# A change to a kernel

A Trainium2 kernel in raw Bass. Each change is traced through the code before it is run; then its result is given, and at the end why.

## The inputs

From the reference program:

~~~python
kernel_name = 'mk_metaformer_d1_conv_nchw256_r2_97c587'
~~~

The reference program's inputs, by name, type and shape:

~~~text
x: float32 [8, 128, 32, 32]
L0_conv_wq: float32 [256, 128, 1, 1]
L0_conv_wk: float32 [256, 128, 3, 3]
L0_conv_wv: float32 [256, 128, 3, 3]
L0_conv_mix: float32 [8, 8]
L0_conv_wo: float32 [256, 256, 1, 1]
L0_conv_bo: float32 [256]
L0_ffn_Wr: float32 [128, 8]
L0_ffn_br: float32 [8]
L0_ffn_ln_g: float32 [8, 128]
L0_ffn_ln_b: float32 [8, 128]
L0_ffn_W1: float32 [8, 128, 512]
L0_ffn_b1: float32 [8, 512]
L0_ffn_W2: float32 [8, 512, 128]
L0_ffn_b2: float32 [8, 128]
~~~

## The kernel

This version passes the check below. Parts that the changes do not touch are left out, as marked.

~~~python
import numpy as np
import concourse.bass as bass
from concourse import mybir
from contextlib import ExitStack
B, C, IMG = 8, 128, 32
TOK = IMG * IMG
HEADS, DH = 8, 32
INNER = HEADS * DH
TAPS = 9
HALFW = IMG // 2
WINO = (1, 2, 0, 3)
EXP, HID = 8, 512
SCALE = DH ** -0.5
P = 128
NB = 512
QC = 4
QT = TOK // QC
KC = TOK // P
UNITS = HEADS * QC
MROW = 3 * DH
VW = INNER + 2
HK = HID // P
NTOK = B * TOK
ROW = C + 2
WROW = (2 * HID + HK, 2 * HID + 1)
NT = 2 * NTOK // NB + EXP - 1
NFULL = 2 * (B - 1) * TOK // NB - EXP + 1
NREST = NT - NFULL
NROWS = EXP * NTOK + 8 * NB
FILL = KC * P
MW = (KC + 1) * EXP
NRK = 53
XR = 6
YR = 5
# ... lines 35 to 41 stand in the diff
    if isinstance(count, int) and count <= 0:
        return
    eng.wait_ge(sem, count)
def build(nc, x, wq, wk, wv, mix, wo, bo, wr, br, ln_g, ln_b, w1, b1, w2, b2,
          pos2, rot_cos, rot_sin, rank, out):
    f32, f32r, i32, ui32 = mybir.dt.float32, mybir.dt.float32r, mybir.dt.int32, mybir.dt.uint32
    ALU, ACT, AX = mybir.AluOpType, mybir.ActivationFunctionType, mybir.AxisListType.X
    x_d = x.rearrange("b c h w -> b c (h w)")
    out_d = out.rearrange("b c h w -> b c (h w)")
    mid_d = nc.dram_tensor("mid", (B, C, TOK), f32, kind="Internal").ap()
    rows_d = nc.dram_tensor("rows", (NROWS, ROW), f32, kind="Internal").ap()
    stk_d = nc.dram_tensor("stk", (4, 2, P, TOK), f32, kind="Internal").ap()
    yrows_d = nc.dram_tensor("yrows", (2 * NTOK, C), f32, kind="Internal").ap()
    wall_d = [nc.dram_tensor(f"wall{i}", (EXP, P, WROW[i]), f32, kind="Internal").ap() for i in range(2)]
    def f(ap):
        return ap.bitcast(f32)
    def bc(ap, shape):
        return ap.to_broadcast(shape)
    ctx = ExitStack()
    with ctx:
        attn = ExitStack()
        def sem(name):
            return ctx.enter_context(nc.semaphore(name))
        def keep(name, shape, dt):
            return ctx.enter_context(nc.sbuf_tensor(name, shape, dt))
        def a_sb(name, shape, dt):
            return attn.enter_context(nc.sbuf_tensor(name, shape, dt))
        def under(name, shape):
            with ExitStack() as early:
                return early.enter_context(nc.sbuf_tensor(name, shape, f32))
        PV = [ctx.enter_context(nc.psum_tensor(f"PV{i}", [P, NB], f32)) for i in range(2)]
        ST = [ctx.enter_context(nc.psum_tensor(f"ST{i}", [P, 2 * NB], f32)) for i in range(2)]
        MX = ctx.enter_context(nc.psum_tensor("MX", [P, 2 * NB], f32))
        def conv_bank(g):
            return ST[g % 4 // 2][:, g % 2 * NB:(g % 2 + 1) * NB]
        ident = keep("ident", [P, P], f32)
        mean_w = keep("mean_w", [P, P], f32)
        mean_c = keep("mean_c", [P, 2], f32)
        ones_row = keep("ones_row", [1, P], f32)
        vec_row = keep("vec_row", [EXP, 3, C], f32)
        b1_row = keep("b1_row", [EXP * HK, P], f32)
        wr_sb = keep("wr_sb", [C, EXP], f32)
        wr_c = keep("wr_c", [C, EXP], f32)
        br_row = keep("br_row", [1, EXP], f32)
# ... lines 86 to 107 left out
        run = keep("run", [P, EXP], f32)
# ... lines 109 to 113 left out
        xt = xr[1][:, :, :].rearrange("p a b -> p (a b)")[:, 0:TOK]
        wch = a_sb("wch", [P, 2, 3, 4, INNER], f32r)
        wcl = a_sb("wcl", [P, 2, 3, 4, INNER], f32r)
        kst = [a_sb(f"kst{i}", [MROW + 1, TOK], f32r) for i in range(2)]
        qst = [a_sb(f"qst{i}", [MROW + 1, TOK], f32r) for i in range(2)]
# ... lines 119 to 121 left out
        lnb = under("lnb", [P, 2, TOK])
        ln_s, ln_x = lnb[:, 0, :], lnb[:, 1, :]
        xh = a_sb("xh", [P, TOK], f32r)
        xl = a_sb("xl", [P, TOK], f32r)
        wqh = a_sb("wqh", [P, INNER], f32r)
        wql = a_sb("wql", [P, INNER], f32r)
        cos_sb = a_sb("cos_sb", [P, TOK], f32)
        sin_sb = a_sb("sin_sb", [P, TOK], f32)
        pos_sb = a_sb("pos_sb", [P, TOK], f32)
# ... lines 131 to 138 left out
        woh = a_sb("woh", [P, 2, 2 * C], f32r)
        wol = a_sb("wol", [P, 2, 2 * C], f32r)
        acc = a_sb("acc", [P, KC, INNER], f32)
        xg = a_sb("xg", [P, TOK], f32)
# ... lines 143 to 145 left out
        eg = tmp[:, :, :].rearrange("p a b -> p (a b)")
        rs = a_sb("rs", [P, 3, KC], f32)
        rl = a_sb("rl", [P, 2], f32)
        mix_sb = a_sb("mix_sb", [P, HEADS * HEADS], f32)
        bo_sb = a_sb("bo_sb", [P, 2], f32)
        hbo = a_sb("hbo", [P, 1], f32)
        RAWC = C * TAPS
        raw_c = [[raw1[:, 0:RAWC], raw1[:, RAWC:2 * RAWC]], [raw1[:, 2 * RAWC:3 * RAWC], raw2[:, 0:RAWC]]]
        raw_q = [raw2[:, RAWC + oc * C:RAWC + (oc + 1) * C] for oc in range(2)]
        raw_o = [raw2[:, RAWC + 2 * C + oc * INNER:RAWC + 2 * C + (oc + 1) * INNER] for oc in range(2)]
        outer = [raw2[:, 2 * RAWC + i * 3 * P:2 * RAWC + (i + 1) * 3 * P].rearrange("p (y c) -> p y c", y=3) for i in range(4)]
        middle = [E32[:, i // 2, i % 2 * 3 * P:(i % 2 + 1) * 3 * P].rearrange("p (y c) -> p y c", y=3) for i in range(4)]
        mixed = [(acc if i < 2 else raw3)[:, :, :].rearrange("p a b -> p (a b)")[:, i % 2 * 6 * P:(i % 2 + 1) * 6 * P]
                 .rearrange("p (s y c) -> p s y c", s=2, y=3) for i in range(4)]
        u32 = rt[:, :, :, :].rearrange("p a b c -> p (a b) c")
        rot_a = [E32[:, i, 0:NB] for i in range(2)]
        rot_s = [E32[:, i, NB:2 * NB] for i in range(2)]
        vt = [a_sb(f"vt{i}", [P, NB], f32) for i in range(2)]
        mix_row = vt[1][0:1, 0:HEADS * HEADS]
        oh = Eh[:, 1, 0:4, :].rearrange("p a b -> p (a b)").rearrange("p (c t) -> p c t", c=2)
        ol = El[:, 1, 0:4, :].rearrange("p a b -> p (a b)").rearrange("p (c t) -> p c t", c=2)
        oh2 = Eh[:, 0, 0:4, :].rearrange("p a b -> p (a b)").rearrange("p (c t) -> p c t", c=2)
        ol2 = El[:, 0, 0:4, :].rearrange("p a b -> p (a b)").rearrange("p (c t) -> p c t", c=2)
        attn_end = attn.pop_all()
        attn_end.close()
        cnt, tiles, cum, drop, cap = (keep(n, [P, EXP], f32) for n in ("cnt", "tiles", "cum", "drop", "cap"))
        used = keep("used", [P, EXP + 1], f32)
        jb = keep("jb", [P, NREST], f32)
        cmp = keep("cmp", [P, EXP, 2 * EXP], f32)
        cml = keep("cml", [P, EXP, EXP], f32)
        ge = keep("ge", [P, NFULL, EXP], f32)
        gd = keep("gd", [P, NFULL, EXP], f32)
        e_f = keep("e_f", [P, NFULL], f32)
        r_f = keep("r_f", [P, NFULL], f32)
        e_list = keep("e_list", [P, NT], i32)
        r_list = keep("r_list", [P, NT], i32)
        wt = [[keep(f"wt{i}{par}", [P, WROW[i]], f32r) for par in range(2)] for i in range(2)]
        xrow = [keep(f"xrow{i}", [P, 4, ROW], f32) for i in range(XR)]
        idx = [keep(f"idx{i}", [P, 4], ui32) for i in range(XR)]
        xnh = [keep(f"xnh{i}", [P, NB], f32r) for i in range(2)]
        xnl = [keep(f"xnl{i}", [P, NB], f32r) for i in range(2)]
        h32 = keep("h32", [P, 2, HK, NB], f32)
        hh = keep("hh", [P, 2, HK, NB], f32r)
# ... lines 189 to 196 stand in the diff
        Y, YT = PV[0][:, :], PV[1][:, :]
        XT = [MX[:, i * NB:(i + 1) * NB] for i in range(2)]
        TX, CB = XT
        s_const = sem("s_const")
        s_ones = sem("s_ones")
        s_negid = sem("s_negid")
        s_wload = sem("s_wload")
        s_tload = sem("s_tload")
        s_wT = sem("s_wT")
        s_wThi = sem("s_wThi")
        s_wTlo = sem("s_wTlo")
        s_mixp = sem("s_mixp")
        s_mix = sem("s_mix")
        s_xt = sem("s_xt")
        s_mean = sem("s_mean")
        s_cent = sem("s_cent")
        s_sq = sem("s_sq")
        s_var = sem("s_var")
        s_rsq = sem("s_rsq")
        s_rstd = sem("s_rstd")
        s_rbc = sem("s_rbc")
        s_xn = sem("s_xn")
        s_xhi = sem("s_xhi")
        s_xin = sem("s_xin")
        s_wa, s_wb, s_wtr = sem("s_wa"), sem("s_wb"), sem("s_wtr")
        s_u = sem("s_u")
        s_uhi = sem("s_uhi")
        s_uin = sem("s_uin")
        s_mc = sem("s_mc")
        s_ms = sem("s_ms")
        s_eo = sem("s_eo")
        s_sd = [sem(f"s_sd{i}") for i in range(2)]
        s_cv = sem("s_cv")
        s_rot = sem("s_rot")
        s_rf = sem("s_rf")
        s_rr = sem("s_rr")
        s_rhi = sem("s_rhi")
        s_rlo = sem("s_rlo")
        s_stk = [sem(f"s_stk{i}") for i in range(2)]
        s_vhi = sem("s_vhi")
        s_vlo = sem("s_vlo")
        s_mx = sem("s_mx")
        s_red = sem("s_red")
# ... lines 240 to 260 left out
        s_rx = sem("s_rx")
        s_rt = sem("s_rt")
        s_xr = sem("s_xr")
        s_lg = sem("s_lg")
        s_rk = sem("s_rk")
        s_fac = sem("s_fac")
        s_nx = sem("s_nx")
        s_rd = sem("s_rd")
        s_re = sem("s_re")
        s_mk = sem("s_mk")
        s_px = sem("s_px")
        s_pr = sem("s_pr")
        s_slot = sem("s_slot")
        s_xc = sem("s_xc")
        s_sc = [sem(f"s_sc{i}") for i in range(2)]
        t_vec = sem("t_vec")
        t_col = sem("t_col")
        t_colv = sem("t_colv")
        t_lnb = sem("t_lnb")
        t_raw = sem("t_raw")
        t_b1 = sem("t_b1")
        t_wst = sem("t_wst")
        t_wo = sem("t_wo")
        t_rx = sem("t_rx")
        t_xr = sem("t_xr")
        t_whi = sem("t_whi")
        t_wlo = sem("t_wlo")
        t_cst = sem("t_cst")
        t_lk = sem("t_lk")
        t_list = sem("t_list")
        t_x = [sem(f"t_x{i}") for i in range(XR)]
        t_w = [[sem(f"t_w{i}{par}") for par in range(2)] for i in range(2)]
        t_xt = sem("t_xt")
        t_xnh, t_xnl = sem("t_xnh"), sem("t_xnl")
        t_h = sem("t_h")
        t_gl = sem("t_gl")
        t_hh = sem("t_hh")
        t_hh1 = sem("t_hh1")
        t_hl = sem("t_hl")
        t_y = sem("t_y")
        t_ye = sem("t_ye")
        t_yt = sem("t_yt")
        t_yw = sem("t_yw")
# ... lines 304 to 313 stand in the diff
        def last_split(hf):
            return (oh2, ol2) if hf == 1 else (oh, ol)
        def table(t, g):
            if g < 4:
                return t[:, g % 2 * NB:(g % 2 + 1) * NB]
            return t[:, :].rearrange("p (t two) -> p two t", two=2)[:, g % 2, :]
        block = ctx.enter_context(nc.Block())
        @block.sync
        def _(sp):
            sp.dma_start(xt, x_d[0, :, :]).then_inc(s_xt, 16)
            for w, d in enumerate((wk, wv)):
                for oc in range(2):
                    sp.dma_start(raw_c[w][oc], d.rearrange("o c y x -> o (c y x)")[oc * P:(oc + 1) * P, :]).then_inc(s_wload, 16)
            for oc in range(2):
                sp.dma_start(raw_q[oc], wq.rearrange("o c y x -> o (c y x)")[oc * P:(oc + 1) * P, :]).then_inc(s_wload, 16)
                sp.dma_start(raw_o[oc], wo.rearrange("o c y x -> o (c y x)")[oc * P:(oc + 1) * P, :]).then_inc(s_wload, 16)
            sp.dma_start(pos_sb[:, :], pos2).then_inc(s_tload, 16)
            sp.dma_start(cos_sb[:, :], rot_cos).then_inc(s_tload, 16)
            sp.dma_start(sin_sb[:, :], rot_sin).then_inc(s_tload, 16)
            sp.dma_start(mix_row[:, :], mix.rearrange("h g -> (h g)").rearrange("(a n) -> a n", a=1)).then_inc(s_tload, 16)
            sp.dma_start(bo_sb[:, :], bo.rearrange("(a p) -> p a", p=P), allow_slow_non_contiguous=True).then_inc(s_tload, 16)
            sp.dma_start(vec_row[:, 0, :], ln_g).then_inc(t_vec, 16)
            sp.dma_start(vec_row[:, 1, :], ln_b).then_inc(t_vec, 16)
            sp.dma_start(b1_row[:, :], b1.rearrange("e (k p) -> (e k) p", p=P)).then_inc(t_vec, 16)
            sp.dma_start(vec_row[:, 2, :], b2).then_inc(t_vec, 16)
            sp.dma_start(wr_sb[:, :], wr).then_inc(t_vec, 16)
            sp.dma_start(br_row[:, :], br.rearrange("(a n) -> a n", a=1)).then_inc(t_vec, 16)
            sp.dma_start(rank_row[:, :], rank).then_inc(t_vec, 16)
            def stacks(b, h):
                par, c, r = h % 2, h // 4, h % 4 * DH
                if h > 0:
                    wait(sp, s_st, b * 64 + 8 * h - 8)
                for row, part in enumerate((2, 3, 2)):
                    sp.dma_start(f(kst[par][row * DH:(row + 1) * DH, :]), stk_d[part, c, r:r + DH, :]).then_inc(s_stk[par], 16)
                for row, part in enumerate((0, 0, 1)):
                    sp.dma_start(f(qst[par][row * DH:(row + 1) * DH, :]), stk_d[part, c, r:r + DH, :]).then_inc(s_stk[par], 16)
            def spill(b, g):
                kind, c, hf = g // 4, g % 4 // 2, g % 2
                wait(sp, s_rlo, b * 8 + g + 1)
                sp.dma_start(stk_d[2 * kind:2 * kind + 2, c, :, hf * NB:(hf + 1) * NB].rearrange("a p t -> p a t"),
                             rt[:, g % 2, :, :]).then_inc(s_sd[g % 2], 16)
            def spilled(b, groups):
                there = b * 64 + 16 * groups
# ... lines 357 to 367 left out
            def raw_weights(w):
                for i in range(2):
                    e = 2 * w + i
                    sp.dma_start(rt[:, i, 0, :], w1[e, :, :]).then_inc(t_raw, 16)
                    sp.dma_start(rt[:, i, 1, :].rearrange("p (k d) -> p k d", d=C),
# ... lines 373 to 418 left out
                batch(b)
            wait(sp, s_cv, 20 * B)
            def load_x(j):
                wait(sp, t_yw, j - XR + 1)
                wait(sp, t_ix, j - XR + 1)
                r = sp.value_load(r_list[0:1, j:j + 1], min_val=0, max_val=NROWS - NB)
                sp.dma_start(xrow[j % XR][:, :, :].rearrange("p i c -> p (i c)"),
                             rows_d[bass.ds(r, NB), :].rearrange("(p i) c -> p (i c)", i=4)).then_inc(t_x[j % XR], 16)
            def load_w(i, j):
                e = sp.value_load(e_list[0:1, j:j + 1], min_val=0, max_val=EXP - 1)
                sp.dma_start(f(wt[i][j % 2][:, :]), wall_d[i][bass.ds(e, 1), :, :].rearrange("a p w -> p (a w)")
                             ).then_inc(t_w[i][j % 2], 16)
            def load_mid(i):
                half = slice(i % 2 * NB, (i % 2 + 1) * NB)
                sp.dma_start(mid_sb[:, i // 2, half], mid_d[i // 2, :, half]).then_inc(t_mid, 16)
            wait(sp, t_list, 2)
            wait(sp, t_wst, 16 * (8 * EXP // 2 + 2))
            for j in range(2):
                load_w(0, j)
            load_w(1, 0)
            for i in range(2):
                wait(sp, s_sc[i], 16 * KC * (B - 1))
            for j in range(XR - 2):
                load_x(j)
            for j in range(NT):
                if j == NFULL - XR + 2:
                    wait(sp, t_list, 4)
                if j + 2 < NT:
                    wait(sp, t_gl, 4 * j + 4)
                    load_w(0, j + 2)
                ahead = j + XR - 2
                if ahead < NFULL or NFULL + 1 < ahead < NT:
                    load_x(ahead)
                if ahead == NFULL + 1:
                    for i in range(2):
                        wait(sp, s_sc[i], 16 * KC * B)
                    for i in range(2):
                        load_x(NFULL + i)
                if j + 1 < NT:
                    wait(sp, t_ye, j)
                    load_w(1, j + 1)
                if j == 6:
                    store_mid(B - 1, 2 * B - 1)
# ... lines 462 to 488 stand in the diff
            pool.wait_ge(s_const, 1)
            nc.gpsimd.affine_select(out=ident[:, :], in_=ident[:, :], compare_op=ALU.not_equal, fill=1.0,
                                    base=0, pattern=[[-1, P]], channel_multiplier=1).then_inc(s_const, 1)
            nc.gpsimd.memset(mean_w[:, :], 1.0 / C).then_inc(s_const, 1)
            nc.gpsimd.memset(mean_c[:, :], 1.0 / C).then_inc(s_const, 1)
            nc.gpsimd.memset(ones_row[:, :], 1.0).then_inc(s_const, 1)
            for t in (uh, ul):
                for at in (0, HALFW + NB):
                    nc.gpsimd.memset(f(t[:, :, at:at + HALFW]), 0.0)
            nc.gpsimd.memset(f(ones_sq[:, :]), 1.0).then_inc(s_const, 1)
            nc.gpsimd.memset(f(vh[:, :, INNER:VW]), 1.0).then_inc(s_const, 1)
            nc.gpsimd.memset(tmp[:, :, :], 0.0).then_inc(s_acc, 2)
            nc.gpsimd.memset(f(mask[:, :]), 0.0).then_inc(s_const, 1)
            nc.gpsimd.memset(f(xr[0][:, :, :]), 0.0).then_inc(s_const, 1)
            nc.gpsimd.memset(vt[0][:, 0:P], 1.0).then_inc(s_const, 1)
            pool.wait_ge(s_const, 10)
            nc.gpsimd.affine_select(out=vt[0][:, 0:P], in_=vt[0][:, 0:P], compare_op=ALU.is_gt, fill=0.0,
                                    base=0, pattern=[[1, P]], channel_multiplier=-1).then_inc(s_tri, 1)
            nc.gpsimd.iota(code[:, :, :], [[-NTOK, 2], [-P, KC]], base=2 * NTOK, channel_multiplier=-1,
                           allow_small_or_imprecise_dtypes=True).then_inc(s_tri, 1)
            nc.gpsimd.iota(ebase[:, :], [[NTOK, EXP]], base=0, channel_multiplier=0,
                           allow_small_or_imprecise_dtypes=True).then_inc(s_tri, 1)
            nc.gpsimd.iota(thr[:, :], [[NB, 2 * EXP]], base=0, channel_multiplier=0,
                           allow_small_or_imprecise_dtypes=True).then_inc(t_cst, 1)
            nc.gpsimd.iota(jt[:, :], [[1, NFULL]], base=0, channel_multiplier=0,
                           allow_small_or_imprecise_dtypes=True).then_inc(t_cst, 1)
            nc.gpsimd.memset(ltri[:, :, :], 1.0).then_inc(t_cst, 1)
            pool.wait_ge(t_cst, 3)
            nc.gpsimd.affine_select(out=ltri[:, :, :], in_=ltri[:, :, :], compare_op=ALU.is_ge, fill=0.0,
                                    base=0, pattern=[[1, EXP], [-1, EXP]], channel_multiplier=0).then_inc(t_cst, 1)
            def outer_sums():
                pool.wait_ge(s_wload, 16 * 8)
                for i in range(4):
                    g = raw_c[i // 2][i % 2].rearrange("o (c y x) -> o y x c", y=3, x=3)
                    nc.gpsimd.tensor_tensor(outer[i], g[:, :, 0, :], g[:, :, 2, :], ALU.add).then_inc(s_wa, 1)
            def mix_input(n):
                even, odd = (ln_x.rearrange("p (y x two) -> p two y x", y=IMG, two=2)[:, i, :, :] for i in range(2))
                u = [u32[:, i, :].rearrange("p (y x) -> p y x", x=HALFW) for i in range(4)]
                last = HALFW - 1
                pool.wait_ge(s_xn, n * 3 + 3)
                w = n - 1 - WPREP
                if 0 <= w < EXP // 2:
                    pool.wait_ge(t_wlo, 4 * w + 4)
# ... lines 532 to 553 left out
            def row_pair(n):
                nc.gpsimd.tensor_copy(xr[1][:, :, 0:C], xr[0][:, :, 0:C]).then_inc(s_xc, 1)
# ... lines 556 to 592 left out
            def index(j):
# ... lines 594 to 596 left out
                nc.gpsimd.tensor_scalar(idx[j % XR][:, :], xrow[j % XR][:, :, C], -1.0, float(2 * NTOK),
                                        ALU.mult, ALU.add).then_inc(t_ix, 1)
            def send(j):
                wait(pool, t_yw, j + 1)
                wait(pool, t_ix, j + 1)
                for i in range(4):
                    nc.gpsimd.indirect_dma_start(
                        out=yrows_d[:, :], out_offset=bass.IndirectOffsetOnAxis(ap=idx[j % XR][:, i:i + 1], axis=0),
                        in_=yrow[j % YR][:, i, :], in_offset=None, bounds_check=2 * NTOK - 1, oob_is_err=False
# ... lines 606 to 621 left out
        for w in range(2):
            for oc in range(2):
                for t3 in range(3):
                    cols = (slice(None), w, t3, slice(None), slice(oc * P, (oc + 1) * P))
# ... lines 626 to 630 left out
        for kk in range(2):
            cols = (slice(None), kk, slice(None))
# ... lines 633 to 636 left out
        def _(pe):
            def mm(o, w, m, start, stop):
                return nc.tensor.matmul(o, w, m, start=start, stop=stop)
            def split3(o, wh, wl, mh, ml, start, stop):
                mm(o, wh, ml, start, False)
                mm(o, wl, mh, False, False)
                return mm(o, wh, mh, False, stop)
            def weights(gs):
                for g in gs:
# ... lines 646 to 650 left out
                    for i, s in enumerate(srcs):
                        last = nc.tensor.transpose(conv_bank(g)[:, i * P:(i + 1) * P], s, ident[:, :])
                    last.then_inc(s_wT, 1)
            def prepare(n, k):
# ... lines 655 to 660 left out
                if k in (2, 3):
                    mm(MX[:, 0:NB], mean_w[:, :], xt[:, (k - 2) * NB:(k - 1) * NB], True, True).then_inc(s_mean, 1)
                if k == 4:
                    wait(pe, s_sq, n + 1)
                    for j in range(KC):
                        last = mm(MX[:, 2 * j:2 * j + 2], ln_s[:, j * P:(j + 1) * P], mean_c[:, :], True, True)
                    last.then_inc(s_var, 1)
                if k in (5, 6):
# ... lines 669 to 673 left out
                    for j in range(KC // 2):
                        last = mm(MX[:, j * P:(j + 1) * P], rs[:, 1, 4 * i + j:4 * i + j + 1].to_broadcast([P, P]),
                                  ident[:, :], True, True)
# ... lines 677 to 691 left out
            def conv(b, cg, i):
                comp, kind, cols = WINO[i], cg // 2, slice(cg % 2 * P, (cg % 2 + 1) * P)
# ... lines 694 to 704 left out
                if kind == 0:
                    inner, edge = slice(0, NB - HALFW), slice(HALFW, NB)
                    wh, wl = (t[:, 0, :, comp, cols] for t in (wch, wcl))
                    mh, ml = (t[:, comp, HALFW:HALFW + NB] for t in (uh, ul))
                    mm(o, wh[:, 1, :], ml, True, False)
                    mm(o, wl[:, 1, :], mh, False, False)
                    split3(o[:, edge], wh[:, 0, :], wl[:, 0, :], mh[:, inner], ml[:, inner], False, False)
                    split3(o[:, inner], wh[:, 2, :], wl[:, 2, :], mh[:, edge], ml[:, edge], False, False)
                    mm(o, wh[:, 1, :], mh, False, True).then_inc(s_cv, 1)
                else:
                    for half in range(2):
                        oh_ = o[:, half * INNER:(half + 1) * INNER]
                        for dy in range(3):
                            at = (2 * (cg - 2) + half) * P + dy * HALFW
# ... lines 719 to 721 left out
            def out_transpose(n, hf):
                if hf == 0:
                    wait(pe, s_acc, (n + 1) * 2 * UNITS + 2)
                for c in range(2):
                    if hf == 1:
                        wait(pe, s_olo, n * 4 + c + 1)
                    for j in range(4):
                        last = nc.tensor.transpose(PV[c][:, j * P:(j + 1) * P],
                                                   acc[:, 4 * hf + j, c * P:(c + 1) * P], ident[:, :])
                    last.then_inc(s_tr, 1)
            def out_project(n, hf):
# ... lines 733 to 735 left out
                for o in range(2):
                    for c in range(2):
                        cols = slice(o * P, (o + 1) * P)
# ... lines 739 to 741 left out
            def route_in(n):
                wait(pe, s_gate, n * 2 + 2)
                for j in range(KC):
                    last = nc.tensor.transpose(MX[:, j * P:(j + 1) * P], xg[:, j * P:(j + 1) * P], ident[:, :])
                last.then_inc(s_rx, 1)
                for j in range(KC):
                    last = mm(PV[0][:, j * EXP:(j + 1) * EXP], xg[:, j * P:(j + 1) * P], wr_c[:, :], True, True)
                last.then_inc(s_rt, 1)
            def prefix(n, red=None):
# ... lines 751 to 756 left out
                mm(o[:, 0:MW], tri[:, :], mask[:, :], True, False)
                for i in range(1, KC + 1):
                    last = mm(o[:, i * EXP:MW], ones_sq[:, :], mask[:, 0:MW - i * EXP], False, i == KC)
                last.then_inc(s_px, 1)
            def bias_through(w, red):
                wait(pe, t_raw, 64 * (w + 1))
                wait(pe, s_red, red)
                for i in range(2):
                    for k in range(HK):
                        last = mm(MX[:, i * HK + k:i * HK + k + 1], rt[:, i, 0, k * P:(k + 1) * P],
                                  vec_col[:, 1, 2 * w + i:2 * w + i + 1], True, True)
                last.then_inc(t_lnb, 1)
            def last_transpose(r):
# ... lines 770 to 774 left out
                for j in range(4):
                    last = nc.tensor.transpose(CB[:, j * P:(j + 1) * P], acc[:, 4 * hf + j, c * P:(c + 1) * P], ident[:, :])
                last.then_inc(s_tr, 1)
            def last_project(hf, o):
# ... lines 779 to 785 left out
                cols = slice(o * P, (o + 1) * P)
# ... lines 787 to 789 left out
            def last_rows(half):
                if half == 0:
# ... lines 792 to 794 left out
                for j in range(4):
                    at = (4 * half + j) * P
                    last = nc.tensor.transpose(CB[:, j * P:(j + 1) * P], xg[:, at:at + P], ident[:, :])
                last.then_inc(t_rx, 1)
            def last_logits():
                wait(pe, t_xr, 2)
                for j in range(KC):
                    last = mm(CB[:, j * EXP:(j + 1) * EXP], xg[:, j * P:(j + 1) * P], wr_c[:, :], True, True)
                last.then_inc(s_rt, 1)
            def max_scores(n, k, p, head=None):
                st, q, _ = par_of(k)
# ... lines 806 to 811 left out
                for i in range(2):
                    last = mm(MX[:, i * NB:(i + 1) * NB], qst[st][0:MROW, q * QT + p * P:q * QT + (p + 1) * P],
                              kst[st][0:MROW, i * NB:(i + 1) * NB], True, True)
                last.then_inc(s_mx, 1)
            def max_row(n, k):
                wait(pe, s_red, 2 * n + 2)
                for p in range(2):
                    last = mm(MX[0:1, p * P:(p + 1) * P], mcol[:, k % 2, p:p + 1], negid[:, :], True, True)
                last.then_inc(s_mt, 1)
            def scores(n, k, p, first=None):
                st, q, _ = par_of(k)
# ... lines 823 to 829 left out
                for j in range(4):
                    jc = 4 * p + j
                    last = mm(ST[p][:, j * QT:(j + 1) * QT], kst[st][:, jc * P:(jc + 1) * P],
                              qst[st][:, q * QT:(q + 1) * QT], True, True)
                last.then_inc(s_st, 1)
            def values(n, k, p, jcs, low=None):
                e = k % 2
                hi, lo = ([t[:, e, jc, p * P:(p + 1) * P] for jc in range(KC)] for t in (Eh, El))
                for jc in jcs:
# ... lines 839 to 842 left out
                    mm(PV[p][:, 0:VW], hi[jc], vh[:, jc, :], jc == 0, False)
                if low is not None:
                    pe.wait_ge(s_vlo, low)
                for jc in jcs:
                    mm(PV[p][:, 0:INNER], hi[jc], vl[:, jc, :], False, False)
                for jc in jcs:
                    if p == 0 and jc % 4 == 0:
                        wait(pe, s_lo, 2 * n + jc // 4 + 1)
                    last = mm(PV[p][:, 0:VW], lo[jc], vh[:, jc, :], False, jc == KC - 1)
                if KC - 1 in jcs:
                    last.then_inc(s_pv, 1)
            def x_transpose(j):
# ... lines 855 to 858 left out
                for i in range(4):
                    last = nc.tensor.transpose(TX[:, i * P:(i + 1) * P], xrow[j % XR][:, i, 0:C], ident[:, :])
# ... lines 861 to 948 left out
            prepare(0, 4)
            pe.wait_ge(s_wload, 16 * 8)
            weights(range(0, 3))
            prepare(0, 5)
            prepare(0, 6)
            weights(range(3, len(setup)))
            pe.wait_ge(s_tload, 16 * 5)
            mm(PV[0][:, 0:HEADS * HEADS], ones_row[:, :], mix_row[:, :], True, True).then_inc(s_mixp, 1)
            pe.wait_ge(t_vec, 16 * 7)
            for i in range(3):
                nc.tensor.transpose(PV[1][:, i * EXP:(i + 1) * EXP], vec_row[:, i, :], ident[0:EXP, 0:EXP])
            nc.tensor.transpose(PV[1][:, 32:64], b1_row[:, :], ident[0:EXP * HK, 0:EXP * HK])
            mm(PV[1][:, 64:64 + EXP], ones_row[:, :], br_row[:, :], True, True)
            mm(PV[1][:, 96:96 + EXP], mean_w[:, :], wr_sb[:, :], True, True)
            mm(PV[1][:, 80:80 + EXP], ones_row[:, :], rank_row[:, :], True, True).then_inc(t_col, 1)
            pe.wait_ge(s_wTlo, len(setup))
            batch(0)
            for b in range(1, B):
                batch(b)
            def hidden(j):
                w = wt[0][j % 2]
                wait(pe, t_w[0][j % 2], 16 * (j // 2 + 1))
                wait(pe, t_xnl, j + 1)
                if j == 0:
                    wait(pe, s_ex, 2 * UNITS * B)
                for k in range(HK):
                    wait(pe, t_gl, 4 * j - 3 + k)
                    split3(H[k], w[:, k * P:(k + 1) * P], w[:, HID + k * P:HID + (k + 1) * P],
                           xnh[j % 2][:, :], xnl[j % 2][:, :], True, True).then_inc(t_h, 1)
            def y_transpose(j):
                wait(pe, t_ye, j + 1)
                wait(pe, t_yw, j)
                for i in range(4):
                    last = nc.tensor.transpose(YT[:, i * P:(i + 1) * P], yev[j % 2][:, i * P:(i + 1) * P], ident[:, :])
                last.then_inc(t_yt, 1)
            def project(j):
                w = wt[1][j % 2]
                wait(pe, t_w[1][j % 2], 16 * (j // 2 + 1))
                wait(pe, t_ye, j)
                for k in range(HK):
                    if k % 2 == 0:
                        wait(pe, t_hl, 2 * j + k // 2 + 1)
                    last = split3(Y, w[:, k * P:(k + 1) * P], w[:, HID + k * P:HID + (k + 1) * P],
# ... lines 992 to 1003 stand in the diff
                if at == (0, "split"):
                    last_transpose(0)
                if at == (0, "hidden"):
                    last_transpose(1)
                if at == (0, "out"):
                    last_transpose(2)
                if at == (1, "hidden"):
                    last_transpose(3)
                if at == (1, "out"):
                    last_project(0, 1)
                if at == (2, "hidden"):
                    last_project(0, 0)
                if at == (2, "out"):
                    last_project(1, 1)
                if at == (3, "hidden"):
                    last_project(1, 0)
                if at == (3, "out"):
                    last_rows(0)
                if at == (4, "hidden"):
                    last_rows(1)
                if at == (4, "out"):
                    last_logits()
                if at == (8, "hidden"):
                    prefix(B - 1)
            hidden(0)
            for j in range(NT):
                if j + 2 < NT:
                    x_transpose(j + 2)
                between(j, "split")
                if j + 1 < NT:
                    hidden(j + 1)
                between(j, "hidden")
                if j > 0:
                    y_transpose(j - 1)
                project(j)
                between(j, "out")
            y_transpose(NT - 1)
            for t in range(2 * B):
                combine(t)
        @block.scalar
        def _(act):
            def copy(o, i, func=ACT.Copy, **kw):
                return nc.scalar.activation(o, i, func, **kw)
            act.wait_ge(s_const, 7)
            copy(negid[:, :], ident[:, :], scale=-1.0).then_inc(s_negid, 1)
            act.wait_ge(s_tri, 1)
            copy(tri[:, :], vt[0][:, 0:P]).then_inc(s_trir, 1)
            def weights(gs):
                for g in gs:
                    hi, _, srcs = setup[g]
# ... lines 1054 to 1096 left out
            def row_copy(n, k):
                st, q, _ = par_of(k)
# ... lines 1099 to 1105 left out
            def row_transposed(n):
# ... lines 1107 to 1109 left out
                copy(xr[0][:, :, 0:C], MX[:, :].rearrange("p (a c) -> p a c", c=C)).then_inc(s_xr, 1)
            def row_norm(n, g):
                wait(act, s_fac, n + 1)
                copy(xr[0][:, g, 0:C], xr[0][:, g, 0:C], ACT.Identity, bias=shift[:, g:g + 1],
# ... lines 1114 to 1213 left out
            def last_row_half(half):
                wait(act, t_rx, half + 1)
                for i in range(2):
                    wait(act, s_sc[i], 16 * KC * (B - 1))
                copy(xr[0][:, 4 * half:4 * half + 4, 0:C], CB.rearrange("p (a c) -> p a c", c=C)).then_inc(t_xr, 1)
            def gelus(j):
                i = j % 2
                for k in range(HK):
# ... lines 1222 to 1225 left out
                    copy(h32[:, i, k, :], H[k], ACT.Gelu, bias=f(wt[0][i][:, 2 * HID + k:2 * HID + k + 1])).then_inc(t_gl, 1)
                    if k == 2:
                        wait(act, t_gl, 4 * j + 2)
                        copy(hh[:, i, 0:2, :].rearrange("p a b -> p (a b)"),
                             h32[:, i, 0:2, :].rearrange("p a b -> p (a b)")).then_inc(t_hh, 1)
# ... lines 1231 to 1270 left out
        def _(dve):
# ... lines 1272 to 1280 left out
            def rsqrt(v, y, t, variance, eps, chain, base, done):
                steps = [lambda: ts(v, variance, eps, None, ALU.add),
                         lambda: ts(y.bitcast(i32), v.bitcast(i32), -0.5, float(0x5f3759df), ALU.mult, ALU.add)]
                for _ in range(3):
# ... lines 1285 to 1291 left out
            def prepare(n, k):
                half = slice((k - 2) % 3 * NB, ((k - 2) % 3 + 1) * NB)
                if k in (2, 3):
                    wait(dve, s_mean, n * 2 + k - 1)
                    tt(ln_x[:, half], xt[:, half], MX[:, 0:NB], ALU.subtract).then_inc(s_cent, 1)
# ... lines 1297 to 1299 left out
                if k in (5, 6):
                    wait(dve, s_rbc, n * 2 + k - 4)
                    tt(ln_x[:, half], ln_x[:, half], MX[:, 0:NB], ALU.mult).then_inc(s_xn, 1)
# ... lines 1303 to 1309 left out
            def mixed_lo(n, h):
                at = (slice(None), slice(2 * h, 2 * h + 2), slice(HALFW, HALFW + NB))
# ... lines 1312 to 1352 left out
            def gate(n, hf):
                cols = slice(hf * NB, (hf + 1) * NB)
# ... lines 1355 to 1362 left out
            def v_lo(b, g):
                cp, odd = g // 2, g % 2
                at = (slice(None), slice(4 * odd + 2 * cp, 4 * odd + 2 * cp + 2), slice(0, INNER))
# ... lines 1366 to 1370 left out
            def exp_lo(n, k, p):
                wait(dve, s_ex, 2 * n + p + 1)
                at = (slice(None), k % 2, slice(4 * p, 4 * p + 4), slice(None))
# ... lines 1374 to 1387 left out
            all3 = (slice(None),) * 3
# ... lines 1389 to 1395 left out
            def route(n, s):
                base = n * NRK
                var, r1, factor = bmv[:, :, 1], ny[:, 0:KC], ny[:, KC:2 * KC]
                if 1 <= s <= 4:
# ... lines 1400 to 1403 left out
                    for j in range(2 * s - 2, 2 * s):
                        nc.vector.bn_stats(bst[:, j, :], xr[0][:, j, 0:C]).then_inc(s_rk, 1)
# ... lines 1406 to 1481 left out
                if s == 39:
                    wait(dve, s_rk, base + 44)
                    nc.vector.reciprocal(xr[0][:, :, C + 1], r_s[:, :]).then_inc(s_rk, 1)
                if s == 40:
                    wait(dve, s_rk, base + 45)
                    tt(xr[1][:, :, C + 1], r_e[:, :], xr[0][:, :, C + 1], ALU.mult).then_inc(s_rk, 1)
                    nc.vector.tensor_copy(xr[0][:, :, C], code[:, 0, :]).then_inc(s_rk, 1)
                    nc.vector.tensor_copy(xr[1][:, :, C], code[:, 1, :]).then_inc(s_rk, 1)
                if s == 41:
                    wait(dve, s_rk, base + 48)
                    ts(code[:, :, :], code[:, :, :], float(-TOK), None, ALU.add).then_inc(s_rk, 1)
# ... lines 1493 to 1510 left out
            def bias_add(w):
                at = slice(2 * HK * w, 2 * HK * (w + 1))
# ... lines 1513 to 1518 left out
            def full_tiles(s):
# ... lines 1520 to 1535 left out
                if s == 5:
                    dve.wait_ge(t_lk, 5)
                    ts(drop[:, :], tiles[:, :], float(-NB), float(NTOK), ALU.mult, ALU.add).then_inc(t_lk, 1)
# ... lines 1539 to 1560 left out
            def rest_tiles(s):
                rest = (slice(None), slice(0, NREST), slice(None))
# ... lines 1563 to 1578 left out
                if s == 5:
                    dve.wait_ge(t_lk, 21)
                    tt(cum[:, :], cum[:, :], cap[:, :], ALU.subtract).then_inc(t_lk, 1)
                    ts(drop[:, :], tiles[:, :], float(-NB), float(NTOK), ALU.mult, ALU.add).then_inc(t_lk, 1)
# ... lines 1583 to 1706 left out
            dve.wait_ge(s_xin, 1)
            nc.vector.memset(acc[:, :, :], 0.0).then_inc(s_nrm, 2)
            dve.wait_ge(t_col, 1)
            nc.vector.tensor_copy(vec_col[:, :, :].rearrange("p a e -> p (a e)"), PV[1][:, 0:3 * EXP])
            nc.vector.tensor_copy(br_sb[:, :], PV[1][:, 64:64 + EXP])
            dve.wait_ge(s_tri, 3)
            nc.vector.tensor_copy(run[:, :], ebase[:, :]).then_inc(s_pr, 1)
            tt(wr_c[:, :], wr_sb[:, :], PV[1][:, 96:96 + EXP], ALU.subtract)
            nc.vector.tensor_copy(rank_sb[:, :], PV[1][:, 80:80 + EXP])
            nc.vector.tensor_copy(b1_col[:, :], PV[1][:, 32:64]).then_inc(t_colv, 1)
            batch(0)
            for b in range(1, B):
                batch(b)
            def last_lo(r):
                hi, lo = last_split(r // 2)
                wait(dve, s_ohi, B * 4 - 4 + r + 1)
                tt(lo[:, r % 2, :], CB, f(hi[:, r % 2, :]), ALU.subtract).then_inc(s_olo, 1)
            def last_gate(hf, step):
                cols_, base = slice(hf * NB, (hf + 1) * NB), (B - 1) * 4 + hf * 2
                if step == 0:
                    wait(dve, s_eg, B * 2 - 1 + hf)
                    ts(eg[:, :], eg[:, :], 1.0, 0.5, ALU.add, ALU.mult).then_inc(s_gch, 1)
                else:
                    wait(dve, s_gch, base + 1)
                    wait(dve, t_wo, 2 * hf + 2)
                    stt(eg[:, :], CB, bo_sb[:, 0:1], eg[:, :], ALU.add, ALU.mult).then_inc(s_gch, 1)
                    wait(dve, s_gch, base + 2)
                    wait(dve, s_xg, B * 16)
                    tt(xg[:, cols_], xg[:, cols_], eg[:, :], ALU.add).then_inc(s_gate, 1)
            def gelu_lo(j, half):
                i = j % 2
                low, exact, high = (t[:, i, 2 * half:2 * half + 2, :].rearrange("p a b -> p (a b)") for t in (hl, h32, hh))
                if half == 0:
                    wait(dve, t_hh, j + 1)
                else:
                    wait(dve, t_gl, 4 * j + 4)
                    nc.vector.tensor_copy(high, exact).then_inc(t_hh1, 1)
                    wait(dve, t_hh1, j + 1)
                tt(low, exact, f(high), ALU.subtract).then_inc(t_hl, 1)
            def weight_out(j):
                wait(dve, t_yt, j + 1)
                if j >= YR:
                    wait(dve, t_sc[j % YR], 64 * (j // YR))
# ... lines 1750 to 1763 stand in the diff
            def between(j, point):
                at = (j, point)
                if at == (0, "split"):
                    last_lo(0)
                if at == (0, "weight"):
                    last_lo(1)
                if at == (1, "split"):
                    last_lo(2)
                if at == (1, "weight"):
                    last_lo(3)
                if at == (2, "split"):
                    last_gate(0, 0)
                if at == (2, "weight"):
                    last_gate(0, 1)
                if at == (3, "split"):
                    last_gate(1, 0)
                if at == (3, "weight"):
                    last_gate(1, 1)
                if at == (4, "weight"):
                    steps(1, 2)
                if at == (5, "split"):
                    logits(B - 1)
                    steps(3, 4)
                if at == (5, "weight"):
                    steps(5, 8)
                if at == (6, "split"):
                    steps(9, 15)
                if at == (6, "weight"):
                    steps(16, 20)
                if at == (7, "split"):
                    steps(21, 28)
                if at == (7, "weight"):
                    steps(29, 33)
                if at == (8, "weight"):
                    steps(37, 37)
                if at == (9, "split"):
                    steps(38, 44)
                if at == (9, "weight"):
                    for s in range(0, 3):
                        rest_tiles(s)
                if at == (10, "split"):
                    for s in range(3, 10):
                        rest_tiles(s)
# ... lines 1807 to 1824 left out
def position_tables():
    one = np.float32
    half = C // 2
    inv = (1.0 / np.power(one(10000.0), np.arange(0, half, 2, dtype=one) / one(half))).astype(one)
    seq = np.linspace(-1.0, 1.0, IMG, dtype=one)
    sinu = seq[None, :] * inv[:, None]
    part_w = np.broadcast_to(sinu[:, None, :], (C // 4, IMG, IMG))
    part_h = np.broadcast_to(sinu[:, :, None], (C // 4, IMG, IMG))
    s = np.concatenate([part_w, part_h], axis=0)
    pos2 = one(2.0) * np.concatenate([np.sin(s), np.cos(s)], axis=0).reshape(C, TOK)
# ... lines 1835 to 1838 left out
    ang = np.concatenate([xs, ys], axis=-1).reshape(TOK, DH // 2)
# ... lines 1840 to 1845 left out
def kernel(**inputs):
# ... lines 1847 to 1858 left out
    args.append(nc.dram_tensor("out_0_dram", (B, C, IMG, IMG), _mybir.dt.float32, kind="ExternalOutput").ap())
# ... lines 1860 to 1862 left out
~~~

## The check

Each version is built for the chip and then run in the instruction-level simulator with its race detector on. The run must end, and the outputs must be finite and agree with the reference within bounds. A version can fail by a data race, a semaphore race, a deadlock, NaN or inf, wrong values, a read of memory that it has not written, or a refusal by the build. The simulator fills memory that was never written with NaN and refuses most reads of bytes that still belong to an earlier tile.

## Change 1, to the kernel above

~~~diff
--- before.py
+++ after.py
@@ -35,7 +35,7 @@
 WPREP = 2
 PAIRED = 8
 SPREAD = [8, 8, 8, 9, 9, 9, 10, 10, 10, 11, 11, 11, 12, 12, 12, 13]
-GAP = 400
+GAP = 400 + 4 * NB
 def first(b):
     return isinstance(b, int) and b == 0
 def wait(eng, sem, count):
@@ -189,8 +189,10 @@
         hl = keep("hl", [P, 2, HK, NB], f32r)
         yev = [keep(f"yev{i}", [P, NB], f32) for i in range(2)]
         yrow = [keep(f"yrow{i}", [P, 4, C], f32) for i in range(YR)]
-        y12 = [[keep(f"y{c}_{i}", [P, 4, C], f32) for c in range(2)] for i in range(4)]
-        ob = [keep(f"ob{i}", [P, NB], f32)[:, :] for i in range(4)]
+        y_more = keep("y_more", [P, 4, TOK], f32)
+        y12 = [(f(t)[:, i, :, :].rearrange("p a b -> p (a b)")[:, c * TOK:(c + 1) * TOK] for c in range(2))
+               for t in (h32, hh, hl) for i in range(2)]
+        y12 = [tuple(pair_) for pair_ in y12] + [(y_more[:, 2 * i, :], y_more[:, 2 * i + 1, :]) for i in range(2)]
         keep("gap", [P, GAP], f32)
         mid_sb = keep("mid_sb", [P, B, TOK], f32)
         H = [ST[k // 2][:, k % 2 * NB:(k % 2 + 1) * NB] for k in range(HK)]
@@ -304,10 +306,10 @@
         t_ix = sem("t_ix")
         t_sc = [sem(f"t_sc{i}") for i in range(YR)]
         t_mid = sem("t_mid")
-        t_c = [sem(f"t_c{i}") for i in range(4)]
+        t_c = [sem(f"t_c{b}") for b in range(B)]
         t_cs = sem("t_cs")
         t_ob = sem("t_ob")
-        t_out = [sem(f"t_out{i}") for i in range(4)]
+        t_out = sem("t_out")
         def par_of(k):
             k %= 2 * QC
             return k // QC, k % QC, k % 2
@@ -462,27 +464,20 @@
                     wait(sp, s_mid, 32 * B)
                 if j >= NFULL and j < NFULL + 2 * B:
                     load_mid(j - NFULL)
-            def load_y(t):
-                b, hf = t // 2, t % 2
-                wait(sp, t_cs, t - 3)
+            def load_y(b):
                 for c in range(2):
-                    at = c * NTOK + b * TOK + hf * NB
-                    sp.dma_start(y12[t % 4][c].rearrange("p i d -> p (i d)"),
-                                 yrows_d[at:at + NB, :].rearrange("(p i) d -> p (i d)", i=4)).then_inc(t_c[t % 4], 16)
-            def store(t):
-                b, hf = t // 2, t % 2
-                wait(sp, t_ob, t + 1)
-                sp.dma_start(out_d[b, :, hf * NB:(hf + 1) * NB], ob[t % 4]).then_inc(t_out[t % 4], 16)
+                    at = c * NTOK + b * TOK
+                    sp.dma_start(y12[b][c], yrows_d[at:at + TOK, :].rearrange("(p i) d -> p (i d)", i=KC)).then_inc(t_c[b], 16)
+            def store(b):
+                wait(sp, t_ob, 2 * b + 2)
+                sp.dma_start(out_d[b, :, :], mid_sb[:, b, :]).then_inc(t_out, 16)
             for i in range(YR):
                 wait(sp, t_sc[i], 64 * ((NT + YR - 1 - i) // YR))
-            for t in range(4):
-                load_y(t)
-            for t in range(2 * B):
-                if t + 4 < 2 * B:
-                    load_y(t + 4)
-                store(t)
-            for i in range(4):
-                sp.wait_ge(t_out[i], 16 * 4)
+            for b in range(B):
+                load_y(b)
+            for b in range(B):
+                store(b)
+            sp.wait_ge(t_out, 16 * B)
         @block.gpsimd
         def _(pool):
             nc.gpsimd.memset(ident[:, :], 0.0).then_inc(s_const, 1)
@@ -992,12 +987,14 @@
                                   hh[:, j % 2, k, :], hl[:, j % 2, k, :], k == 0, k == HK - 1)
                 last.then_inc(t_y, 1)
             def combine(t):
-                wait(pe, t_c[t % 4], 32 * (t // 4 + 1))
+                b, half = t // 2, t % 2
+                wait(pe, t_c[b], 32)
                 wait(pe, t_ob, t - 1)
                 for i in range(4):
-                    o = XT[t % 2][:, i * P:(i + 1) * P]
-                    mm(o, y12[t % 4][0][:, i, :], ident[:, :], True, False)
-                    last = mm(o, y12[t % 4][1][:, i, :], ident[:, :], False, True)
+                    o = XT[half][:, i * P:(i + 1) * P]
+                    at = slice((4 * half + i) * C, (4 * half + i + 1) * C)
+                    mm(o, y12[b][0][:, at], ident[:, :], True, False)
+                    last = mm(o, y12[b][1][:, at], ident[:, :], False, True)
                 last.then_inc(t_cs, 1)
             def between(j, point):
                 at = (j, point)
@@ -1750,14 +1747,12 @@
                 w = xrow[j % XR][:, :, C + 1:C + 2].to_broadcast([P, 4, C])
                 tt(yrow[j % YR][:, :, :], YT.rearrange("p (i d) -> p i d", d=C), w, ALU.mult).then_inc(t_yw, 1)
             def add_out(t):
-                b, hf = t // 2, t % 2
+                b, half = t // 2, t % 2
                 wait(dve, t_cs, t + 1)
                 if t == 0:
                     wait(dve, t_mid, 16 * 2 * B)
-                if t >= 4:
-                    wait(dve, t_out[t % 4], 16 * (t // 4))
-                tt(ob[t % 4].rearrange("c (p i) -> c i p", i=4), XT[t % 2].rearrange("c (i p) -> c i p", i=4),
-                   mid_sb[:, b, hf * NB:(hf + 1) * NB].rearrange("c (p i) -> c i p", i=4), ALU.add).then_inc(t_ob, 1)
+                o = mid_sb[:, b, :].rearrange("c (p i) -> c i p", i=KC)[:, 4 * half:4 * half + 4, :]
+                tt(o, XT[half].rearrange("c (i p) -> c i p", i=4), o, ALU.add).then_inc(t_ob, 1)
             def steps(a, z):
                 for s in range(a, z + 1):
                     route(B - 1, s)
~~~

### Trace

1. Hunks in order.
- `GAP` goes from 400 to 400 + 4 * NB, which is 2448 floats per partition.
- `y12` and `ob` tiles are removed. `y_more` [P, 4, 1024] is added. `y12` is rebuilt as views over `h32`, `hh`, `hl`, plus two pairs in `y_more`.
- `t_c` becomes one semaphore per image (8), and `t_out` becomes a single semaphore.
- SP: `load_y(b)` loads a whole image per DMA, two DMAs each, with no wait inside. `store(b)` stores `mid_sb[:, b, :]`.
- PE: `combine(t)` reads `y12[b][c]` at column blocks and writes XT[half], which are banks of MX.
- DVE: `add_out(t)` adds in place into `mid_sb`.

2. Space. The removed tiles are y12, 8 tiles of 2 KiB = 16384 bytes, and ob, 4 tiles of 2 KiB = 8192 bytes, 24576 in all. The added ones are y_more, 4 * 1024 * 4 = 16384 bytes, and 4 * 512 * 4 = 8192 bytes of gap, 24576 in all. The sum is unchanged, and `mid_sb` keeps its address relative to the attention-phase tiles beneath it. `y_more` occupies addresses that `y12` held, and it is first written at the end, by `load_y`.

3. Shapes of the views. `h32`, `hh` and `hl` are [P, 2, HK, NB] with HK = 512 // 128 = 4. One index i gives 4 * 512 = 2048 elements, split as c * 1024, so two halves of TOK. That matches a [128, 1024] load of `"(p i) d -> p (i d)", i=KC` with KC = 8. The bitcast `f(t)` is applied to the tensor itself rather than to a slice; the printed lines do not show whether the handle offers it, and nothing rests on this here.

4. Which bytes does each y12 pair name? The lines are:
`y12 = [(f(t)[:, i, :, :]...[:, c * TOK:(c + 1) * TOK] for c in range(2)) for t in (h32, hh, hl) for i in range(2)]`
`y12 = [tuple(pair_) for pair_ in y12] + [...]`
The inner parentheses form a generator expression, not a tuple. Only its outermost iterable, `range(2)`, is evaluated when it is made. Its body `f(t)[:, i, ...]` runs when it is consumed, and it takes `t` and `i` from the enclosing list comprehension's cells at that time.

5. Running it by hand: the comprehension makes six generators at (h32,0), (h32,1), (hh,0), (hh,1), (hl,0), (hl,1). None of them is consumed meanwhile. When the list is complete the shared cells hold t = hl and i = 1. Only then does the second line call `tuple(pair_)`. Generator 0 yields f(hl)[:, 1] columns 0:1024 and then 1024:2048. Generator 1 yields the same two views, and so do generators 2 to 5. The second line consumes too late to preserve the loop values. The printed `even, odd = (... for i in range(2))` differs, since it is unpacked in the same statement.

6. So y12[0] to y12[5] all alias `hl[:, 1, :, :]`, while y12[6] is y_more rows 0 and 1, and y12[7] is rows 2 and 3, which are distinct.

7. Do waits order the loads into that one region? SP runs `for b in range(B): load_y(b)`, and `load_y` contains no `wait`. At b = 0, c = 0 the DMA writes hl[:, 1] floats 0:1024 from yrows rows 0:1024, t_c[0] += 16. At b = 1, c = 0 the DMA writes the same floats from rows 1024:2048, t_c[1] += 16. The same happens at b = 2 to 5. The Trainium skill's DMA page says that two DMAs through one engine or queue are not ordered in their writes, and that the completion semaphore is the only ordering available. No wait separates these, so the write-after-write pair is unordered. This holds on every schedule.

8. The readers. `combine(0)` waits `t_c[0]` ≥ 32 and reads y12[0][0][:, 0:128], again hl[:, 1]. The DMAs of b = 1 to 5 do not wait for `combine(0)`, so the read also races with their writes. Even without detection, images 0 to 5 would share whichever data landed last, giving wrong values.

9. Remaining places: is the buffer idle at the time of the loads? Before `load_y`, SP waits `t_sc[i]` for all sends. Send j needs `t_yw` j + 1, which follows `t_yt` and `y_transpose(j)`; that waits `t_ye` j + 1, after project(j). With NT = 32 + 7 = 39, project(38) has finished reading `hh` and `hl`, and DVE wrote `hl` before that. So reuse against the expert phase is ordered.

10. Index mapping. For t = 1, half = 1, block i reads columns (4 + i) * 128, the tokens 8p + 4 + i. The output view `"c (p i) -> c i p", i=KC` at 4:8 places them at 8p + 4 + i. For t = 15, b = 7, half = 1 behaves the same. This mapping is right.

11. PSUM reuse. `combine(t)` waits `t_ob` ≥ t - 1, so the bank with the same half was emptied by add_out(t - 2). PE and DVE then sit in different banks. Each block's start matmul clears bits for the bank, but the previous block's pair is already finished, so no open group is damaged.

12. In-place add and store. add_out(0) waits `t_mid` 16 * 16, all 16 loads. `store(b)` waits `t_ob` ≥ 2b + 2, both halves. Later adds touch other b. `t_out` is awaited only at its total, 16 * 8, so sharing it leaves no ambiguous intermediate wait. Each `t_c[b]` gets exactly 32 from two loads. These close.

13. Weighing: the one fault is the late binding of `t` and `i`, which makes six image pairs one region. Its first visible effect is the second image's load overlapping the first image's load with no semaphore between them, certain on every schedule. Wrong values would come only at the final comparison. The forecast is a reported data race on `hl`, among the `load_y` DMAs or against `combine`.

Verdict before the run: it fails with a data race (chance of passing: 4 in 100).

### Result

The version failed with a data race.

~~~text
RaceCondition: Single-core race (core 0)
WRITE(hl) without proper synchronization with prior op WRITE(hl) that updates t_c0 to 16, but this WRITE only waited on t_c0 >= 0. Both are SDMA packets (numbered per (queue, engine) ring, over the whole run, in the order their producers registered them): prior is packets on HWDGE queue of SP (qSPDynamicHW) engines 0,1,2,3,4,5,6,7,8,9,10,11,12,13,14,15 (#751 on engine 0); current is packets on HWDGE queue of SP (qSPDynamicHW) engines 0,1,2,3,4,5,6,7,8,9,10,11,12,13,14,15 (#753 on engine 0): same ring (engine 0), but no packet from #751 up to (not including) #753 carries DMB or WB, and a bit on [cut]
Prior Instruction I-2684 :  SP DMACopy wait:S[t_sc4]>=448 out=[dt.float32@hl_set+2048:[[4096, 128], [1, 1024]]] in=[dt.float32@yrows_set:[[1024, 128], [1, 1024]]] queue=qSPDynamicHW mode=Copy oob_is_err=True cce_op=AluOpType.bypass single_packet=False ant_dge_precooked=True  update:S[t_c0]+=16
Current Instruction I-2686 :  SP DMACopy out=[dt.float32@hl_set+2048:[[4096, 128], [1, 1024]]] in=[dt.float32@yrows_set+131072:[[1024, 128], [1, 1024]]] queue=qSPDynamicHW mode=Copy oob_is_err=True cce_op=AluOpType.bypass single_packet=False ant_dge_precooked=True  update:S[t_c1]+=16
~~~

## Trying a fix

Steps 4 to 7 found this fault. `WRITE(hl)` I-2684 (`t_c0`) and I-2686 (`t_c1`, source +131072, image 1) both name `hl_set+2048`, the late-bound view. A repair must evaluate each pair while `t` and `i` are current; the message is cut.

~~~diff
--- before.py
+++ after.py
@@ -191,5 +191,5 @@
         yrow = [keep(f"yrow{i}", [P, 4, C], f32) for i in range(YR)]
         y_more = keep("y_more", [P, 4, TOK], f32)
-        y12 = [(f(t)[:, i, :, :].rearrange("p a b -> p (a b)")[:, c * TOK:(c + 1) * TOK] for c in range(2))
+        y12 = [tuple(f(t)[:, i, :, :].rearrange("p a b -> p (a b)")[:, c * TOK:(c + 1) * TOK] for c in range(2))
                for t in (h32, hh, hl) for i in range(2)]
         y12 = [tuple(pair_) for pair_ in y12] + [(y_more[:, 2 * i, :], y_more[:, 2 * i + 1, :]) for i in range(2)]
~~~

Each pair is now built inside its own iteration, so the eight images take sixteen disjoint regions and the loads no longer need ordering among themselves; the later `tuple(pair_)` is harmless. New exposure: the loads now also overwrite `h32` and `hh`, whose last readers precede the final sends through `t_hl`, `project`, `t_ye` and `t_yw`. The token mapping and the in-place `mid_sb` add were never reached by the run, a small remaining risk. Chance of passing: 91 in 100.

The patched version passed the check.

The pass confirms that building each pair in its own iteration removes the race; the patched version was not run on a chip. The patch cures the fault, adds no wait and gives up no part of the change. One run cannot prove each hunk separately. The forecast's chain through `t_ye` rests partly on left-out lines, since the code that raises it is not printed. The printed lines show no second place to mend.

## Why change 1 failed

The Trainium skill's DMA page states the deciding rule: DMAs on one queue are not ordered in their writes, and only a completion semaphore orders them. Before the change, separate tiles for four `load_y` calls (two DMAs each) in flight and `wait(sp, t_cs, t - 3)` before reuse protected these lines. A chip would be harmed (not run): `combine` for images 0 to 5 reads one shared buffer after waiting only for its own `t_c[b]`, so another image's load can overwrite the data first.

The trace in hindsight. The forecast before the first run was right, by the real cause: steps 4 and 5 found the late binding, and step 7 the missing wait.

Step 8 overstates: "images 0 to 5 would share whichever data landed last". `combine(0)` needs only `t_c[0]` at 32, so it may read before later loads land; images may get their own, another's or mixed data.

The counts recompute: 24576 bytes both ways, NT = 39, 256 for `t_mid`, 128 for `t_out`. The build settles step 3's doubt about `f(t)` on a handle. Step 9's link from `t_ye` back to `project` rests on left-out lines; the pass of the patched version fits it for the checker. The trace named no separate second fault; the race of the `combine` reads with later loads shares this cause and is gone in the patched version.

To carry over. When a change builds buffer views in nested comprehensions, check whether the inner one is a generator consumed after the outer loop ends, and list the bytes each entry really names before judging loads that carry no wait between them.
